# A change to a kernel

A Trainium2 kernel in raw Bass. Each change is traced through the code before it is run; then its result is given, and at the end why.

## The inputs

From the reference program:

~~~python
kernel_name = 'mk_sandwich_d2_jaxref_r8_82e15a'
~~~

The reference program's inputs, by name, type and shape:

~~~text
L0_attn_x: float32 [4, 1024, 128]
L0_attn_Wq: float32 [128, 128]
L0_attn_Wk: float32 [128, 128]
L0_attn_Wv: float32 [128, 128]
L0_attn_Wo: float32 [128, 128]
L0_ffn_centroids: float32 [8, 128]
L0_ffn_ln_g: float32 [8, 128]
L0_ffn_ln_b: float32 [8, 128]
L0_ffn_w1: float32 [8, 512, 128]
L0_ffn_b1: float32 [8, 512]
L0_ffn_w2: float32 [8, 128, 512]
L0_ffn_b2: float32 [8, 128]
L1_attn_W_qkv: float32 [128, 384]
L1_attn_b_qkv: float32 [384]
L1_attn_W_proj: float32 [128, 128]
L1_attn_b_proj: float32 [128]
L1_ffn_ln_scale: float32 [128]
L1_ffn_ln_bias: float32 [128]
L1_ffn_attn_w: float32 [128, 128]
L1_ffn_attn_b: float32 [128]
L1_ffn_gate_w: float32 [8, 128]
L1_ffn_w1: float32 [8, 128, 512]
L1_ffn_b1: float32 [8, 512]
L1_ffn_w2: float32 [8, 512, 128]
L1_ffn_b2: float32 [8, 128]
L1_ffn_next_w: float32 [128, 128]
L1_ffn_next_b: float32 [128]
~~~

## The kernel

This version passes the check below. Parts that the changes do not touch are left out, as marked.

~~~python
from contextlib import ExitStack
import concourse.bass as bass
import numpy as np
from concourse import mybir
P = 128
D = 128
B, S = 4, 1024
TB = S // P
T = B * TB
H, HD = 16, 8
GH = 4
G = H // GH
E0, F0 = 8, 512
FC = F0 // P
EPS = 1e-5
STOP = 99
SCALE = HD ** -0.5
LOW = -3.0e38
F32 = mybir.dt.float32
BF16 = mybir.dt.bfloat16
I32 = mybir.dt.int32
U32 = mybir.dt.uint32
ALU = mybir.AluOpType
ACT = mybir.ActivationFunctionType
AX = mybir.AxisListType
class Scope:
    def __init__(self, nc, ctx, phase=""):
        self.nc, self.ctx, self.phase = nc, ctx, phase
    def sb(self, name, shape, dt=F32):
        return self.ctx.enter_context(self.nc.sbuf_tensor(self.phase + name, shape, dt))
    def ps(self, name, shape, dt=F32):
        return self.ctx.enter_context(self.nc.psum_tensor(self.phase + name, shape, dt))
    def sem(self, name):
        return self.ctx.enter_context(self.nc.semaphore(self.phase + name))
class Moments:
    def __init__(self, m, name):
        self.stats, self.mv = m.sb(name + "_stats", [P, TB, 6]), m.sb(name + "_mv", [P, TB, 2])
        self.var, self.inv, self.rstd = (m.sb(f"{name}_{k}", [P, TB]) for k in ("var", "inv", "rstd"))
class MomentSems:
    def __init__(self, m):
        self.steps, self.inv = m.sem("moment_steps"), m.sem("inverse_variance_ready")
def moments(dve, s, apart, ln, n, rows):
    base = n * (2 * TB + 1)
    for t in range(TB):
        dve.bn_stats(ln.stats[:, t, :], rows(t)).then_inc(s.steps, 1)
    dve.wait_ge(s.steps, base + TB)
    dve.sem_inc(apart, 1)
    for t in range(TB):
        dve.bn_aggr(ln.mv[:, t, :], ln.stats[:, t, :]).then_inc(s.steps, 1)
    dve.wait_ge(s.steps, base + 2 * TB)
    dve.tensor_scalar(ln.var[:, :], ln.mv[:, :, 1], EPS, None, ALU.add).then_inc(s.steps, 1)
    dve.wait_ge(s.steps, base + 2 * TB + 1)
    dve.reciprocal(ln.inv[:, :], ln.var[:, :]).then_inc(s.inv, 1)
def row_tile(A, b, t):
    return A[:, bass.ds(b * TB + t, 1), :].rearrange("p a d -> p (a d)")
def pairs(eng, body):
    with eng.Fori(0, B // 2 - 1) as p:
        body(p, False)
    body(B // 2 - 1, True)
def project_heads(nc, io, keep):
    X, ident, Q4, K4, Vg = keep["X"], keep["ident"], keep["Q4"], keep["K4"], keep["Vg"]
    tri, Vone = keep["tri"], keep["Vone"]
    with ExitStack() as ctx:
        m = Scope(nc, ctx, "p1_")
        W = m.sb("l0_w", [P, 5, D])
        rope = m.sb("rope", [P, 2, S])
        pads = m.sb("pads", [P, 2, S], BF16)
        ln = [Moments(m, f"x{h}") for h in range(2)]
        xn = m.sb("xn", [P, 2, TB, D])
        xnT = m.sb("xnT", [P, 2, S])
        part_c = m.sb("part_c", [P, 2, S])
        part_s = m.sb("part_s", [P, 2, S])
        rot = m.sb("rot", [P, 2, S])
        rest = m.sb("rest", [P, 2, S])
        split = m.sb("split", [P, 2, 2, 3, S], BF16)
        bank = [m.ps(f"proj{i}", [P, S]) for i in range(4)]
        s_x, s_w = [m.sem(f"x_loaded{b}") for b in range(B)], m.sem("w_loaded")
        s_c = m.sem("constants_made")
        s_pad = m.sem("pads_stored")
        s_ln = MomentSems(m)
        s_rt, s_xn = m.sem("rstd_ready"), m.sem("xn_ready")
        s_tr = m.sem("xn_transposed")
        s_xnT = m.sem("xnT_ready")
        s_p = m.sem("projected")
        s_r = m.sem("rotary_products")
        s_v = m.sem("v_projected")
        s_vk = m.sem("v_kept")
        s_rot = m.sem("rotated")
        s_p1, s_p2, s_p3 = m.sem("part1_done"), m.sem("part2_done"), m.sem("part3_done")
        s_r1 = m.sem("rest_done")
        s_out = [m.sem(f"parts_stored{h}") for h in range(2)]
        apart = keep["apart"]
        block = ctx.enter_context(nc.Block())
        assert B == 4
        @block.sync
        def _(sp):
            rows = io["x"].rearrange("b (t p) d -> b p t d", p=P)
            for b in range(B):
                sp.dma_start(X[:, b * TB:(b + 1) * TB, :], rows[b]).then_inc(s_x[b], 16)
# ... lines 100 to 179 left out
                    act.wait_ge(s_tr, 2 * p + h + 3)
                    act.activation(xnT[:, h, :], bank[JOBS.index(f"t{h}") % 4][:, :], ACT.Copy).then_inc(s_xnT, 1)
                def first_part(h, w):
                    n = 4 * p + 2 * h + w
                    act.wait_ge(s_rot, n + 1)
                    act.wait_ge(s_out[h], 32 * p + 32)
                    act.activation(split[:, h, w, 0, :], rot[:, w, :], ACT.Copy).then_inc(s_p1, 1)
                def second_part(h, w):
                    n = 4 * p + 2 * h + w
                    act.wait_ge(s_r1, n + 3)
                    act.activation(split[:, h, w, 1, :], rest[:, w, :], ACT.Copy).then_inc(s_p2, 1)
                def keep_v(h):
                    act.wait_ge(s_v, 2 * p + h + 1)
                    act.sem_inc(apart["act"], 1)
                    act.activation(Vg[:, bass.ds((2 * p + h) * G, G), :, :],
                                   bank[JOBS.index(f"v{h}") % 4][:, :].rearrange("p (t g r) -> p g t r", t=TB, g=G),
                                   ACT.Copy).then_inc(s_vk, 1)
                for h in range(2):
                    act.wait_ge(s_ln.inv, 2 * p + h + 1)
                    act.activation(ln[h].rstd[:, :], ln[h].inv[:, :], ACT.Sqrt).then_inc(s_rt, 1)
                keep_xnT(0)
                first_part(0, 0)
                keep_xnT(1)
                second_part(0, 0)
                keep_v(0)
                first_part(0, 1)
                second_part(0, 1)
                first_part(1, 0)
                second_part(1, 0)
                keep_v(1)
                first_part(1, 1)
                second_part(1, 1)
        @block.tensor
        def _(pe):
            pe.sem_inc(s_tr, 2)
            pe.wait_ge(s_c, 2)
            pe.wait_ge(s_w, 32)
            with pe.Fori(0, B // 2) as p:
                def turned(h):
                    out = bank[JOBS.index(f"t{h}") % 4]
                    pe.wait_ge(s_xn, TB * (2 * p + h + 1))
                    for t in range(TB):
                        mm = pe.transpose(out[:, t * P:(t + 1) * P], xn[:, h, t, :], ident[:, :])
                    mm.then_inc(s_tr, 1)
                def product(what, h):
                    out, j = bank[JOBS.index(f"{what}{h}") % 4], "qQkK".index(what)
                    for c in range(2):
                        mm = pe.matmul(out[:, c * 512:(c + 1) * 512], W[:, j, :], xnT[:, h, c * 512:(c + 1) * 512],
                                       start=True, stop=True)
                    mm.then_inc(s_p, 1)
                def values(h):
                    out = bank[JOBS.index(f"v{h}") % 4]
                    for t in range(TB):
                        mm = pe.matmul(out[:, t * P:(t + 1) * P], xnT[:, h, t * P:(t + 1) * P], W[:, 4, :],
                                       start=True, stop=True)
                    mm.then_inc(s_v, 1)
                pe.wait_ge(s_r, 8 * p + 2)
                turned(0)
                pe.wait_ge(s_xnT, 2 * p + 1)
                pe.wait_ge(s_r, 8 * p + 3)
                product("q", 0)
                pe.wait_ge(s_r, 8 * p + 4)
                product("Q", 0)
                pe.wait_ge(s_vk, 2 * p + 1)
                product("k", 0)
                product("K", 0)
                pe.wait_ge(s_r, 8 * p + 5)
                turned(1)
                pe.wait_ge(s_r, 8 * p + 6)
                values(0)
                pe.wait_ge(s_xnT, 2 * p + 2)
                pe.wait_ge(s_r, 8 * p + 7)
                product("q", 1)
                pe.wait_ge(s_r, 8 * p + 8)
                product("Q", 1)
                product("k", 1)
                pe.wait_ge(s_vk, 2 * p + 2)
                product("K", 1)
                pe.wait_ge(s_r, 8 * p + 9)
                values(1)
# ... lines 260 to 266 stand in the diff
    [(4, 0, 512, "first"), (5, 0, 512, "first"), (1, 0, 256, "only"), (5, 512, 256, "last")],
    [(3, 0, 512, "only"), (4, 512, 128, "last"), (7, 512, 512, "last"), (6, 512, 384, "last")],
]
def span(step):
    c, kb = STEPS[step]
    q0 = max(c * 512, kb * P)
    return q0, (c + 1) * 512 - q0
def causal_attention(nc, io, keep):
    ident, Q4, K4, Vg, Vone, tri = (keep[k] for k in ("ident", "Q4", "K4", "Vg", "Vone", "tri"))
    NB = G * NS
    with ExitStack() as ctx:
        m = Scope(nc, ctx, "p2_")
        PT = m.sb("probs", [P, 3, GH, 512])
        rowmax = m.sb("rowmax", [P, 2, GH, TB])
        half_max = m.sb("half_max", [P, 2, GH, 4])
        negmax = m.sb("negmax", [GH * TB, P])
        max_rest = m.sb("max_rest", [GH * TB, 2, P])
        max_parts = m.sb("max_parts", [GH * TB, 3, P], BF16)
        o_sb = m.sb("o_sb", [P, 2, 512])
        st = [m.ps(f"st{i}", [P, 2, 512]) for i in range(2)]
        sq = [m.ps(f"sq{i}", [P, 512]) for i in range(3)]
        o_ps = m.ps("o_ps", [P, 512])
        mt = st[1][0:GH * TB, 1, 0:P]
        s_ops = [m.sem(f"operands_loaded{g}") for g in range(G)]
        s_st, s_exp = m.sem("scores_ready"), m.sem("exps_done")
        s_diag = m.sem("diagonal_masked")
        s_pv = m.sem("pv_done")
        s_sq, s_max = m.sem("score_rows_ready"), m.sem("maxima_done")
        s_mt, s_neg = m.sem("maxima_transposed"), m.sem("maxima_negated")
        s_sp = m.sem("maxima_split_steps")
        s_row = m.sem("maxima_rows_stored")
        s_v = m.sem("v_group_ready")
        s_o = m.sem("o_evacuated")
        s_oout = [m.sem(f"o_stored{c}") for c in range(2)]
        apart = keep["apart"]
        block = ctx.enter_context(nc.Block())
        def batches(eng, body):
            with eng.Fori(0, B - 1) as b:
                body(b, False)
            body(B - 1, True)
        def load(sp, b, g):
            rows = slice(32 * g, 32 * g + 32)
            for i in range(3):
                for dst, src, parts in ((Q4, io["q_parts"], [i, i, i]), (K4, io["k_parts"], [0, 1, 2])):
                    src = src[parts[0]:parts[0] + 1] if parts[0] == parts[2] else src
                    src = src[:, bass.ds(b, 1), rows, :].rearrange("j b (d h) s -> (j b) d (h s)", h=GH).broadcast_to([3, HD, GH * S])
                    sp.dma_start(dst[24 * i:24 * i + 24, g, :, :].rearrange("p h s -> p (h s)"), src).then_inc(s_ops[g], 16)
        OPS = 6 * 16
        @block.sync
        def _(sp):
            for c in range(2):
                sp.sem_inc(s_oout[c], 16)
            for g in range(G):
                load(sp, 0, g)
            def max_rows(n, buf):
                sp.wait_ge(s_sp, 5 * n + 10)
                for i in range(3):
                    sp.dma_start(Q4[96 + i:97 + i, buf, :, :].rearrange("a h (t q) -> a (h t) q", q=P),
                                 max_parts[:, i, :]).then_inc(s_row, 16)
            def store_o(b, g, c):
                sp.wait_ge(s_o, 2 * (G * b + g) + c + 2)
                sp.dma_start(io["heads_out"][bass.ds(b * G + g, 1), :, c * 512:(c + 1) * 512].rearrange("a r s -> r (a s)"),
                             o_sb[:, c, :]).then_inc(s_oout[c], 16)
            max_rows(0, 0)
            def body(b, last):
                for g in range(G):
                    if not (last and g == G - 1):
                        max_rows(b * G + g + 1, (g + 1) % G)
                    store_o(b, g, 0)
                    if not last:
                        sp.wait_ge(s_st, 2 * NS * (b * G + g + 1))
                        load(sp, b + 1, g)
                    store_o(b, g, 1)
            batches(sp, body)
            for c in range(2):
                sp.wait_ge(s_oout[c], 16 * (B * G + 1))
        @block.tensor
        def _(pe):
            def scores(b, i, hp, last=False):
                if last and i >= NB:
                    return
                final = last and i // NS == G - 1
                g, s = i // NS % G, i % NS
                b = b + i // NB
                c, kb = STEPS[s]
                q0, w = span(s)
                if s == 0 and hp == 0:
                    pe.wait_ge(s_row, 48 * (b * G + g + 1))
                u = 2 * ((b * G + g) * NS + s) + hp
                pe.wait_ge(s_exp, u + 1)
                if s == TURN and hp == 1 and not final:
                    pe.wait_ge(s_neg, b * G + g + 3)
                for h in (0, 1):
                    mm = pe.matmul(st[hp][:, h, 0:w], K4[:, g, 2 * hp + h, kb * P:(kb + 1) * P],
                                   Q4[:, g, 2 * hp + h, q0:q0 + w], start=True, stop=True)
                mm.then_inc(s_st, 1)
            def maxima(b, i, j, last=False):
                if last and i >= NB:
                    return
                g, ms = i // NS % G, i % NS
                b = b + i // NB
                if ms == 0 and j == 0:
                    pe.wait_ge(s_ops[g], OPS * (b + 1))
                qb, k0, w, _ = MAX_STEPS[ms % 3][j]
                n = 4 * ((b * G + g) * NS + ms) + j
                pe.wait_ge(s_max, n + 1)
                pe.matmul(sq[(4 * ms + j) % 3][:, 0:w], Q4[0:96, g, ms // 3, qb * P:(qb + 1) * P],
                          K4[0:96, g, ms // 3, k0:k0 + w], start=True, stop=True).then_inc(s_sq, 1)
            def transpose_max(n, par):
                pe.wait_ge(s_max, 4 * NS * (n + 1) + 3)
                pe.wait_ge(s_neg, n + 1)
                pe.matmul(mt, rowmax[:, par, :, :].rearrange("p h t -> p (h t)"), ident[:, :],
                          is_transpose=True, start=True, stop=True).then_inc(s_mt, 1)
            def pv(b, i):
                g, s = i // NS, i % NS
                c, kb = STEPS[s]
                q0, w = span(s)
                n = b * G + g
                if s == 0:
                    pe.wait_ge(s_v, n + 1)
                if kb == 0:
                    pe.wait_ge(s_o, 2 * n + c + 1)
                if kb >= 4 * c:
                    pe.wait_ge(s_diag, TB * n + kb + 1)
                else:
                    pe.wait_ge(s_exp, 2 * (n * NS + s) + 4)
                for j in range(GH):
                    mm = pe.matmul(o_ps[32 * j:32 * j + 32, q0 - c * 512:512], Vone[:, g % 2, kb, j, :],
                                   PT[:, s % 3, j, 0:w], start=(kb == 0), stop=(kb == 4 * c + 3))
                mm.then_inc(s_pv, 1)
            for i in range(MAX_LEAD):
                for j in range(4):
                    maxima(0, i, j)
                if i == NS - 1:
                    transpose_max(0, 0)
            for i in range(ST_LEAD):
                scores(0, i, 0)
# ... lines 404 to 416 stand in the diff
            batches(pe, body)
        @block.vector
        def _(dve):
            def maxima(b, i):
                g, ms = i // NS % G, i % NS
                b = b + i // NB
                h = ms // 3
                n0 = 4 * ((b * G + g) * NS + ms)
                if ms == 0:
                    dve.wait_ge(s_mt, b * G + g + 1)
                for j, (qb, k0, w, how) in enumerate(MAX_STEPS[ms % 3]):
                    dve.wait_ge(s_sq, n0 + j + 1)
                    bank = sq[(4 * ms + j) % 3]
                    out = rowmax[:, g % 2, h, qb:qb + 1]
                    part = half_max[:, g % 2, h, qb - 4:qb - 3] if qb >= 4 else None
                    if how == "first":
                        dve.tensor_reduce(part, bank[:, 0:w], AX.X, ALU.max).then_inc(s_max, 1)
                        continue
                    if how == "last":
                        dve.wait_ge(s_max, n0 + j + 3)
                    dve.sem_inc(apart["dve"], 1)
                    dve.tensor_tensor_reduce(out=bank[:, 0:w], in0=bank[:, 0:w], in1=tri[:, 512 - w:512], scale=1.0,
                                             scalar=(LOW if how == "only" else part), op0=ALU.add, op1=ALU.max,
                                             accum_out=out).then_inc(s_max, 1)
            dve.sem_inc(s_max, 3)
            dve.sem_inc(s_mt, 2)
            for i in range(MAX_LEAD):
                maxima(0, i)
            def body(b, last):
                for i in range(NB):
                    if not (last and i + MAX_LEAD >= NB):
                        maxima(b, i + MAX_LEAD)
# ... lines 449 to 463 stand in the diff
                act.activation(negmax[:, :], mt, ACT.Copy, scale=-1.0).then_inc(s_neg, 1)
            act.sem_inc(s_exp, 2)
            act.sem_inc(s_o, 1)
# ... lines 467 to 480 stand in the diff
                        act.wait_ge(s_pv, b * NB + i + 4)
                        act.wait_ge(s_oout[c], 16 * n + 16)
                        act.activation(o_sb[:, c, :], o_ps[:, :], ACT.Copy).then_inc(s_o, 1)
            batches(act, body)
        @block.gpsimd
        def _(pool):
            def v_group(n, par):
                pool.wait_ge(s_pv, NS * n - NS + 3)
                pool.sem_inc(apart["pool"], 1)
                pool.tensor_copy(Vone[:, par, :, :, 0:HD],
                                 Vg[:, bass.ds(n, 1), :, :].rearrange("p a t (h d) -> p (a t) h d", h=GH)).then_inc(s_v, 1)
                pool.wait_ge(s_v, n + 1)
            def split_max(n, first=False):
                pool.wait_ge(s_neg, n + 2)
                if not first:
                    pool.wait_ge(s_row, 48 * n)
                src = negmax[:, :]
                for i in range(3):
                    pool.sem_inc(apart["pool"], 1)
                    pool.tensor_copy(max_parts[:, i, :], src).then_inc(s_sp, 1)
                    pool.wait_ge(s_sp, 5 * n + 2 * i + 6)
                    if i < 2:
                        pool.tensor_tensor(max_rest[:, i, :], src, max_parts[:, i, :], ALU.subtract).then_inc(s_sp, 1)
                        pool.wait_ge(s_sp, 5 * n + 2 * i + 7)
                        src = max_rest[:, i, :]
            def mask(b, i):
                s = i % NS
                c, kb = STEPS[s]
                if kb < 4 * c:
                    return
                pool.wait_ge(s_exp, 2 * (b * NB + i) + 4)
                pool.sem_inc(apart["pool"], 1)
                part = PT[:, s % 3, :, 0:P]
                pool.affine_select(out=part, in_=part, compare_op=ALU.is_ge, fill=0.0, base=0,
                                   pattern=[[0, GH], [1, P]], channel_multiplier=-1).then_inc(s_diag, 1)
                pool.wait_ge(s_diag, TB * G * b + TB * (i // NS) + kb + 1)
            pool.sem_inc(s_pv, 3)
            pool.sem_inc(s_sp, 5)
            pool.tensor_copy(Vone[:, 0, :, :, 0:HD], Vg[:, 0, :, :].rearrange("p t (h d) -> p t h d", h=GH)).then_inc(s_v, 1)
            pool.wait_ge(s_v, 1)
            split_max(0, first=True)
            for i in range(ST_LEAD):
                mask(0, i)
            def body(b, last):
                for i in range(NB):
                    g, s = i // NS, i % NS
                    if not (last and i + ST_LEAD >= NB):
                        mask(b, i + ST_LEAD)
                    if not (last and g == G - 1):
                        if s == 3:
                            v_group(b * G + g + 1, (g + 1) % 2)
                        if s == 5:
                            split_max(b * G + g + 1)
            batches(pool, body)
RING = 4
MAXTILES = -(-(T + E0 - 1) // RING) * RING
def merge_heads(nc, io, keep):
    X, ident, XN, XH = keep["X"], keep["ident"], keep["XN"], keep["XH"]
    with ExitStack() as ctx:
        m = Scope(nc, ctx, "p3_")
        Wo = m.sb("wo", [P, D])
        C = m.sb("centroids", [P, E0])
        sums = m.sb("sums", [P, S // 2])
        inv_sums = m.sb("inv_sums", [P, S // 2])
        att = m.sb("att", [P, B, S])
        inv = m.sb("inv", [P, B, S])
        attT = m.sb("attT", [P, 2, S])
        yn, xn = (m.sb(n, [P, 2, TB, D]) for n in ("yn", "xn"))
        ln = [[Moments(m, f"{k}{h}") for k in ("y", "x")] for h in range(2)]
        var2, inv2, rstd2 = (m.sb(n, [P, 2, 2, TB]) for n in ("var2", "inv2", "rstd2"))
        xnT = m.sb("xnT", [P, 2, S])
        y_ps = [m.ps(f"y_ps{h}", [P, TB, D]) for h in range(2)]
        t_ps = m.ps("t_ps", [P, S])
        a_ps = [m.ps(f"a_ps{h}", [P, TB, E0]) for h in range(2)]
        s_w, s_ew = m.sem("w_loaded"), m.sem("expert_weights_loaded")
        s_sums, s_is, s_iout = m.sem("sums_loaded"), m.sem("sums_inverted"), m.sem("inverted_sums_stored")
        s_att, s_inv = m.sem("att_loaded"), m.sem("inverted_sums_loaded")
        s_attT, s_y = m.sem("attT_ready"), m.sem("y_ready")
        s_ln = MomentSems(m)
        s_in, s_rt, s_v2 = s_ln.inv, m.sem("rstd_ready"), m.sem("var2_steps")
# ... lines 561 to 691 left out
def route(nc, io, keep):
    XH, aff, pos, gate, tile_expert = keep["XH"], keep["aff"], keep["pos"], keep["gate"], keep["tile_expert"]
    NE = T * E0
    with ExitStack() as ctx:
# ... lines 696 to 703 left out
        before = m.sb("before", [P, P], BF16)
# ... lines 705 to 712 left out
        last = m.sb("last", [P, E0])
# ... lines 714 to 763 left out
        def _(act):
            act.wait_ge(s_d, 1)
            act.activation(e_neg[:, :], top[:, :], ACT.Exp, scale=-1.0).then_inc(s_e, 1)
# ... lines 767 to 813 left out
def experts(nc, io, keep):
    ident, tile_expert = keep["ident"], keep["tile_expert"]
    with ExitStack() as ctx:
# ... lines 817 to 911 left out
        def _(dve):
            def scale(k, r):
# ... lines 914 to 924 left out
            scale(0, 0)
            scale(0, 1)
            def body(k, last):
                for r in range(RING):
                    i = k * RING + r
                    if not (last and r + 2 >= RING):
                        scale(k, r + 2)
# ... lines 932 to 1062 left out
def banded_attention(nc, io, keep):
    ident, qT, kT, VP, Y = (keep[k] for k in ("ident", "qT", "kT", "VP", "Y"))
    with ExitStack() as ctx:
# ... lines 1066 to 1121 left out
        def _(pe):
            def scores(b, i):
                n = b * TB + i
                pe.wait_ge(s_q[i % 4], 16 * (b * (TB // 4) + i // 4 + 1))
                pe.wait_ge(s_x, n + 1)
                for c in range(2):
                    mm = pe.matmul(s_ps[i % 2][:, c * 512:(c + 1) * 512], q[:, i % 4, :],
                                   kT[:, bass.ds((b + i // TB) * S + c * 512, 512)], start=True, stop=True)
                mm.then_inc(s_s, 1)
# ... lines 1131 to 1137 left out
            def pv(b, i):
                n = b * TB + i
                pe.wait_ge(s_pt, n + 2)
                pe.wait_ge(s_o, n + 3)
                for k in range(TB):
                    mm = pe.matmul(y_ps[i % 2][:, :], pT[:, i % 2, k, :],
                                   VP[:, bass.ds((b + i // TB) * TB + k, 1), :].rearrange("p a d -> p (a d)"),
                                   start=(k == 0), stop=(k == TB - 1))
                mm.then_inc(s_y, 1)
            for i in range(QK_LEAD):
                scores(0, i)
            transpose(0, 0)
            pv(0, 0)
            def body(b, last):
                for i in range(TB):
                    if ahead(last, i + PV_LEAD):
                        transpose(b, i + PV_LEAD)
                    if ahead(last, i + QK_LEAD):
                        scores(b, i + QK_LEAD)
                    if ahead(last, i + PV_LEAD):
                        pv(b, i + PV_LEAD)
            batches(pe, body)
        @block.scalar
        def _(act):
            def scale(b, i):
# ... lines 1163 to 1165 left out
                act.activation(x[:, i % 4, :], s_ps[i % 2][:, :], ACT.Copy, scale=SCALE).then_inc(s_x, 1)
            def exps(b, i):
                n = b * TB + i
                act.wait_ge(s_f, 3 * (n + 5))
                act.wait_ge(s_t, n + 1)
                act.wait_ge(s_o, n + 1)
                act.activation(probs[:, i % 2, :], f[:, i % 2, :], ACT.Exp, bias=neg[:, i % 2:i % 2 + 1], scale=UNIT,
                               accum_out=total[:, i % 4:i % 4 + 1]).then_inc(s_e, 1)
# ... lines 1174 to 1180 left out
            for i in range(QK_LEAD):
                scale(0, i)
            exps(0, 0)
            keep_t(0, 0)
            exps(0, 1)
            def body(b, last):
                for i in range(TB):
                    if ahead(last, i + PV_LEAD):
                        keep_t(b, i + PV_LEAD)
                    if ahead(last, i + EXP_LEAD):
                        exps(b, i + EXP_LEAD)
                    if ahead(last, i + QK_LEAD):
                        scale(b, i + QK_LEAD)
# ... lines 1194 to 1212 left out
        def _(dve):
# ... lines 1214 to 1219 left out
            def band(b, i):
# ... lines 1221 to 1228 left out
                dve.tensor_tensor_reduce(out=f[:, i % 2, :], in0=factor[:, :], in1=x[:, i % 4, :], scale=1.0, scalar=LOW,
# ... lines 1230 to 1259 left out
def ffn_inputs(nc, io, keep):
    X, Y, ident, XA = (keep[k] for k in ("X", "Y", "ident", "XA"))
    with ExitStack() as ctx:
# ... lines 1263 to 1319 left out
        def _(act):
# ... lines 1321 to 1326 left out
            def body(p, last):
# ... lines 1328 to 1335 left out
                for h in range(2):
                    act.wait_ge(s_tr, 4 * p + 3 + h)
                    act.activation(hT[:, h, :], t_ps[h][:, :], ACT.Identity, scale=vec[:, 0:1], bias=vec[:, 1:2]).then_inc(s_T, 1)
# ... lines 1339 to 1559 left out
        for name, shape in (("f_w1", [P, E1, F0]), ("f_w2", [P, E1, FC, D]), ("next_w", [P, D]),
                            ("f_b12", [P, E1, FC + 1]), ("next_b_rows", [P, D])):
# ... lines 1562 to 1579 left out
def kernel(**inputs):
# ... lines 1581 to 1625 left out
    build(nc, io, STOP)
    return run_bass_kernel_spmd(nc, [feed], core_ids=[0]).results[0]["out_0"]
~~~

## The check

Each version is built for the chip and then run in the instruction-level simulator with its race detector on. The run must end, and the outputs must be finite and agree with the reference within bounds. A version can fail by a data race, a semaphore race, a deadlock, NaN or inf, wrong values, a read of memory that it has not written, or a refusal by the build. The simulator fills memory that was never written with NaN and refuses most reads of bytes that still belong to an earlier tile. The race detector takes semaphore waits and drains, with what follows from them, as order. Queue order serves between TensorE's matmuls and transposes, except in the row-tile case below; on another engine it does not order a compute instruction's write after an earlier compute instruction's read, whatever the distance. It also counts as data races, when nothing orders them, two engines on one PSUM bank and 32-partition quadrant, reads included; two matmuls from different row tiles of one tiling mode into one bank and quadrant; and two Pool instructions in which different Q7 cores both read or both write the same 16 partitions, the cores being counted from each operand's start partition. A wait on an engine's compute instruction covers its earlier compute instructions. Most reads of SBUF or PSUM bytes last written under another tensor's name are refused, padding included.

## Change 1, to the kernel above

~~~diff
--- before.py
+++ after.py
@@ -260,7 +260,7 @@
 JOBS = ["t0", "q0", "Q0", "k0", "K0", "t1", "v0", "q1", "Q1", "k1", "K1", "v1"]
 STEPS = [(0, kb) for kb in range(4)] + [(1, kb) for kb in range(8)]
 NS = len(STEPS)
-ST_LEAD, MAX_LEAD = 2, 20
+ST_LEAD, MAX_LEAD = 2, 21
 TURN = 6
 MAX_STEPS = [
     [(6, 0, 512, "first"), (0, 0, 128, "only"), (7, 0, 512, "first"), (2, 0, 384, "only")],
@@ -404,13 +404,13 @@
                 scores(0, i, 1)
             def body(b, last):
                 for i in range(NB):
+                    scores(b, i + ST_LEAD, 0, last)
+                    maxima(b, i + MAX_LEAD, 0, last)
                     if i % NS == TURN - ST_LEAD and not (last and i // NS == G - 1):
                         pe.wait_ge(s_exp, 2 * (b * NB + i + ST_LEAD) + 2)
                         transpose_max(b * G + i // NS + 1, (i // NS + 1) % 2)
-                    scores(b, i + ST_LEAD, 0, last)
-                    maxima(b, i + MAX_LEAD, 0, last)
+                    maxima(b, i + MAX_LEAD, 1, last)
                     scores(b, i + ST_LEAD, 1, last)
-                    maxima(b, i + MAX_LEAD, 1, last)
                     maxima(b, i + MAX_LEAD, 2, last)
                     pv(b, i)
                     maxima(b, i + MAX_LEAD, 3, last)
@@ -449,15 +449,16 @@
             batches(dve, body)
         @block.scalar
         def _(act):
-            def exps(b, i):
+            def exps(b, i, hp, last=False):
+                if last and i >= NB:
+                    return
                 s = i % NS
                 _, w = span(s)
                 n = (b * G) * NS + i
                 act.wait_ge(s_pv, n + 1)
-                for hp in range(2):
-                    act.wait_ge(s_st, 2 * n + hp + 1)
-                    act.activation(PT[:, s % 3, 2 * hp:2 * hp + 2, 0:w], st[hp][:, :, 0:w], ACT.Exp,
-                                   scale=SCALE).then_inc(s_exp, 1)
+                act.wait_ge(s_st, 2 * n + hp + 1)
+                act.activation(PT[:, s % 3, 2 * hp:2 * hp + 2, 0:w], st[hp][:, :, 0:w], ACT.Exp,
+                               scale=SCALE).then_inc(s_exp, 1)
             def negate(n):
                 act.wait_ge(s_mt, n + 3)
                 act.wait_ge(s_sp, 5 * n + 5)
@@ -467,14 +468,15 @@
             act.sem_inc(s_neg, 1)
             negate(0)
             for i in range(ST_LEAD):
-                exps(0, i)
+                exps(0, i, 0)
+                exps(0, i, 1)
             def body(b, last):
                 for i in range(NB):
                     g, s = i // NS, i % NS
+                    exps(b, i + ST_LEAD, 0, last)
                     if s == TURN - ST_LEAD and not (last and g == G - 1):
                         negate(b * G + g + 1)
-                    if not (last and i + ST_LEAD >= NB):
-                        exps(b, i + ST_LEAD)
+                    exps(b, i + ST_LEAD, 1, last)
                     if s in (3, NS - 1):
                         c = int(s > 3)
                         n = b * G + g
~~~

### Trace

1. The diff, in order.
 - `MAX_LEAD` 20 → 21. This touches the PE and DVE prologues, both bodies, `sq`, `rowmax`, `half_max`, `s_max`, `s_sq`, `s_mt` and `s_ops`.
 - PE body: `scores(...,0)` and `maxima(...,0)` move ahead of the `s_exp` wait and `transpose_max`; `maxima 1` moves ahead of `scores(...,1)`. Banks `st[0]`, `st[1]` (holding `mt`) and `sq`.
 - ACT `exps` handles one half per call and has its own `last` guard. It touches `PT`, `s_pv`, `s_st` and `s_exp`.
 - ACT prologue calls both halves.
 - ACT body: half 0, then `negate`, then half 1.

2. Counts on `s_exp`. It starts at 2, so after half hp of step k it is 2k+hp+3. Order on ACT stays (k,0), (k,1). PE `scores` waits for u+1 = 2k+hp+1, which means half hp of step k-1 has finished. For k=6: hp 0 waits for 13, which is (5,0) done; hp 1 waits for 14, which is (5,1) done. Neither `st` half is overwritten before it is read.

3. Does the moved transpose hit `st[1]` under a reader? At i=4, b=0, PE waits `s_exp` ≥ 2*6+2 = 14, so (5,1) has finished reading `st[1]`. ACT may run (6,0) meanwhile, but that reads `st[0]`, two other banks. (6,1) waits `s_st` ≥ 14, which only `scores(6,1)` supplies, and that is issued after the transpose. At i=16 the wait is 38, again the end of step 17. The bank is free of other engines.

4. `mt` after the transpose. `s_mt` starts at 2; transposes 0 and 1 bring it to 3 and 4. `negate(1)` waits for 4. `s_neg` starts at 1, `negate(0)` gives 2, `negate(1)` gives 3. `transpose_max(1)` waits `s_neg` ≥ 2, so the old `mt` was read. `scores(6,1)` waits `s_neg` ≥ n+3 = 3, so it cannot overwrite `mt` before `negate(1)` reads it. The `s == TURN and hp == 1 and not final` condition matches the ACT condition: step index 6 belongs to iteration s=4 of the same group. On the last batch, g=3, both sides skip.

5. Can ACT and PE block each other at s=4? PE: `scores(6,0)`, `maxima(25,0)`, wait 14, transpose, `maxima(25,1)`, `scores(6,1)`. ACT: (6,0) needs `s_pv` ≥ 7, meaning four `pv` done, 0 to 3; `pv(3)` is in PE's preceding iteration. It needs `s_st` ≥ 13, supplied by `scores(6,0)`, now ahead of the transpose. Then `negate(1)` needs the transpose, which needs (5,1), already past in ACT's order. Then (6,1) follows `scores(6,1)`. Had `scores(6,0)` remained behind the transpose, only `scores(6,1)` would wait on `s_neg`; here the two orders match and no cycle appears.

6. Pool in that cycle. `negate(1)` needs `s_sp` ≥ 10, split 0 finished, in the Pool prologue. `split_max(1)` sits at s=5 and waits `s_neg` ≥ 3. The masks before it, at steps 6 and 7, are c=1, kb=2 and 3, and return at once. `v_group(1)` at s=3 waits `s_pv` ≥ 3. The step 8 mask comes after the split, and its `pv` comes later on PE. For group n, `s_row` ≥ 48(n+1) asks for rows 0..n, stored before group n was scored. Pool closes nothing into a loop.

7. Lead 21, prologue. PE issues steps 0 to 20, with `transpose_max(0)` at i=11 after `s_max` ≥ 51 = 3+48. DVE steps 0 and 12 wait `s_mt` ≥ 1 and 2, both met by the initial 2. The first body trip issues step 21 on both engines, so nothing is skipped or repeated. Last batch: both stop at i+21 ≥ 48, the last being i=26. `transpose_max(15)` is at i=28 and waits for 48*16+3, all of it issued.

8. Now step 24, the first of group n+2, is issued at s=3 of group n, ahead of `transpose_max(n+1)` at s=4. Does DVE stall or overwrite? DVE waits `s_mt` ≥ (n+2)+1 = n+3, which is transpose n, issued a group earlier (for n=0, in the prologue). So DVE proceeds, and `maxima(25,0)` on PE, whose `s_max` wait needs the third-last maximum, is served. The bytes written are parity n%2; transpose n+1 reads parity (n+1)%2. Group n+3 starts at s=3 of the next group and waits n+4, transpose n+1. No cycle, no overlap.

9. `half_max` is written by "first" and read by "last" on DVE. Queue order alone would not order a later write after an earlier read. The reuse two groups on comes after the `s_mt` wait, and transpose n waited `s_max` ≥ 48(n+1)+3, which covers every read of group n. The wait closes it. Within a step, `s_max` ≥ n0+j+3 with the initial 3 covers the earlier indices up to n0+j-1. For "last" at j=3 of type 1, its "first" is j=1; for type 2, the firsts lie in earlier steps.

10. `sq` banks: index (4ms+j)%3, and 48 is divisible by 3, so rotation continues over groups. Matmul idx waits `s_max` ≥ idx+1, meaning idx-3 is consumed, the same bank's prior user. Placing `maxima 1` before `scores 1` keeps the index order 0,1,2,3.

11. `s_ops` is now waited on one iteration earlier. Group 4 (slot 0, batch 1) is needed at i=27. Its load follows `max_rows(1)`, `store_o(0,0)` and `s_st` ≥ 24; step 11 is scored at i=9. `split_max(1)` depends on `negate(1)` at i=4. Group 5 is needed at i=39; its load needs `s_st` ≥ 48, reached at i=21, and `max_rows(2)` from i=17. All precede the wait. The reload of slot 0 waits for group 0's last scores, later in PE order than every maxima of group 0, so no reader remains.

12. `PT` and `o_ps`. Each half waits `s_pv` ≥ k+1, so `pv(k-3)`, the former user of slot s%3, is finished; `pv` itself waited for `s_diag` where Pool wrote. `pv(k)` waits 2k+4, both halves, directly or, where Pool wrote, through Pool's mask. The evacuation at s=3 waits `s_pv` ≥ i+4, which is `pv(i)`, and PE reaches it after `scores(i+2,1)`, needing only (i+1,1). `pv(4)` waits `s_o` ≥ 2n+2, given at ACT's s=3, before (6,0). The last batch guard `last and i >= NB` gets i+2, the same cut as before on both engines.

13. New operands: none change shape, dtype or memory. Each semaphore in question keeps a single incrementing engine with rising counts; the `s_ops` loads for a next batch are issued only after the earlier wait was passed.

14. Weighing. No fault was found. The riskiest new access is the transpose into `mt` while ACT may be reading the new half 0; `pe.wait_ge(s_exp, 2 * (b * NB + i + ST_LEAD) + 2)` closes it for `st[1]`. The DVE run-ahead closes by `dve.wait_ge(s_mt, b * G + g + 1)`. The forecast is a pass.

Verdict before the run: it passes the check (chance of passing: 91 in 100).

### Result

The version passed the check.

## Why change 1 passed

A near version failed with a data race:

~~~text
PsumBankConflict: PSUM bank conflict (core 0): DVE READ(p2_sq2) and the earlier PE WRITE(p2_sq2) both use PSUM bank 6, partitions 0-31, and nothing orders them: the earlier instruction is PE instruction #190 and engine DVE is only synchronized with PE instructions through #186.
Prior Instruction I-1067 :  PE Matmult wait:S[p2_maxima_done]>=R[PE_tmp_1049] out=[dt.float32@p2_sq2_set:[[512, 128], [1, 512]]] in=[dt.bfloat16@k_operands_set+6144:[[16384, 96], [1, 512]], dt.bfloat16@q_operands_set+6528:[[16384, 96], [1, 128]]] start_tensor_calc=True stop_tensor_calc=True tile_size=(128, 128) tile_position=(0, 0)  update:S[p2_score_rows_ready]++1
[cut]
~~~

From that version to this one (the hunks that bear on the fault; 4 others are left out):

~~~diff
--- before.py
+++ after.py
@@ -405,15 +405,13 @@
             def body(b, last):
                 for i in range(NB):
+                    scores(b, i + ST_LEAD, 0, last)
+                    maxima(b, i + MAX_LEAD, 0, last)
                     if i % NS == TURN - ST_LEAD and not (last and i // NS == G - 1):
                         pe.wait_ge(s_exp, 2 * (b * NB + i + ST_LEAD) + 2)
                         transpose_max(b * G + i // NS + 1, (i // NS + 1) % 2)
-                    maxima(b, i + MAX_LEAD, 0, last)
-                    maxima(b, i + MAX_LEAD, 0, last)
-                    scores(b, i + ST_LEAD, 0, last)
-                    maxima(b, i + MAX_LEAD, 0, last)
-                    pv(b, i)
                     maxima(b, i + MAX_LEAD, 1, last)
                     scores(b, i + ST_LEAD, 1, last)
                     maxima(b, i + MAX_LEAD, 2, last)
+                    pv(b, i)
                     maxima(b, i + MAX_LEAD, 3, last)
             batches(pe, body)
~~~

The easiest break was in the rotation of the three `sq` banks. DVE's only proof that a score block is complete is `dve.wait_ge(s_sq, n0 + j + 1)`. That counts PE increments, so it holds only while every `maxima` index is issued exactly once and in order. The new PE body does this: `maxima` 0, 1, 2, 3 appear once each per step, with the transpose and `scores` merely placed between them. PE's `pe.wait_ge(s_max, n + 1)` then leaves a bank alone until its previous block is reduced.

The near version issued `maxima(b, i + MAX_LEAD, 0, last)` three times. With its lead of 20, the first trip has n = 80 and bank 80 % 3 = 2. The message's Q offset 6528 is 4096 + 2048 + 3*128, which is that very block. The first copy raises `s_sq` to 81 and releases DVE. All three copies wait only for `s_max` ≥ 81, so a later copy rewrites `sq2` while DVE reads it. Numbers #186 and #190 fit the first and third copies, with the second copy and two `scores` matmuls between (likely). The PSUM page states the rule: two engines on one bank and quadrant at once is a collision, reads included.

On a chip. No chip run of this version is shown, and a pass in the simulator leaves that open.

The trace in hindsight. The forecast was right. Step 10 decided it: index order 0, 1, 2, 3 kept, and index n waits until n-3 is consumed. Steps 3 to 5 and 8 close the transpose and the longer lead with correct counts.

Step 13 is false in "keeps a single incrementing engine": `s_mt` is raised by DVE (`dve.sem_inc(s_mt, 2)`) and PE, and `s_pv` by Pool (`pool.sem_inc(s_pv, 3)`) and PE. The waits still hold: `negate(0)` needs 3, both sources together, and no `pv` can precede the first `exps`.

The result settles, for the simulator, the doubts about a cycle around `negate` and about DVE running ahead.

To carry over. When matmuls are reordered around a rotating set of PSUM banks guarded by counting semaphores, check that each index is still issued exactly once and in order, since an extra issue rewrites a bank that the first issue's increment has already released to the reader.
